# A change to a kernel

A Trainium2 kernel in raw Bass. Each change is traced through the code before it is run; then its result is given, and at the end why.

## The inputs

From the reference program:

~~~python
kernel_name = 'mk_cond_seq_d2_seqx_r2_dc1fb7'
~~~

The reference program's inputs, by name, type and shape:

~~~text
x: float32 [8, 512, 512]
condB_vol: float32 [8]
itok_B_34_63: int32 [8]
fside_Bx16xSxS_0: float32 [8, 16, 512, 512]
mask_Bx1xSxS_bk0: bool [8, 1, 512, 512]
L0_cond_w1: float32 [512, 2048]
L0_cond_b1: float32 [2048]
L0_cond_w2: float32 [2048, 512]
L0_cond_b2: float32 [512]
L0_cond_pd_w: float32 [512, 4]
L0_cond_pd_b: float32 [4]
L0_cond_vqc_w: float32 [2, 4, 3]
L0_cond_pu_w: float32 [4, 512]
L0_cond_pu_b: float32 [512]
L0_cond_q_scale: float32 [1]
L0_cond_ln_g: float32 [512]
L0_cond_ln_b: float32 [512]
L1_cond_W_ada: float32 [512, 1024]
L1_cond_b_ada: float32 [1024]
L1_cond_Wq: float32 [512, 512]
L1_cond_bq: float32 [512]
L1_cond_Wk: float32 [512, 512]
L1_cond_bk: float32 [512]
L1_cond_Wv: float32 [512, 512]
L1_cond_bv: float32 [512]
L1_cond_Wo: float32 [512, 512]
L1_cond_bo: float32 [512]
L1_cond_W1: float32 [512, 2048]
L1_cond_b1: float32 [2048]
L1_cond_W2: float32 [2048, 512]
L1_cond_b2: float32 [512]
L1_cond_g2: float32 [512]
L1_cond_beta2: float32 [512]
~~~

## The kernel

This version passes the check below. Parts that the changes do not touch are left out, as marked.

~~~python
from contextlib import ExitStack
import numpy as np
import concourse.bass as bass
from concourse import mybir
F32 = mybir.dt.float32
F32R = mybir.dt.float32r
BF16 = mybir.dt.bfloat16
U8 = mybir.dt.uint8
I32 = mybir.dt.int32
ALU = mybir.AluOpType
ACT = mybir.ActivationFunctionType
AX = mybir.AxisListType
P = 128
B, S, D, F, H = 8, 512, 512, 2048, 16
HD = D // H
KT = D // P
TT = S // P
FT = F // P
WIRES, LAYERS = 4, 2
DIM = 2 ** WIRES
EPS = 1e-5
PI = float(np.pi)
INV_2PI = float(1 / (2 * np.pi))
ROUND = 1.5 * 2.0 ** 23
# ... lines 25 to 27 left out
PI_BELOW = 3.1415925
MASKED = -3e38
Q_SCALE = float(HD) ** -0.5
DENSE = ["w1", "b1", "w2", "b2"]
def each_batch(eng, body):
    body(0, True, False)
    with eng.Fori(1, B - 1) as b:
        body(b, False, False)
    body(B - 1, False, True)
def rows(t):
    return t.rearrange("(t p) n -> p t n", p=P)
def wait_apart(eng, passed, *waits):
    for sem, value in waits:
        eng.wait_ge(sem, value)
    eng.sem_inc(passed, 1)
class Chain:
    def __init__(self, eng, sem):
        self.eng, self.sem, self.base, self.n = eng, sem, 0, 0
    def at(self, base):
        self.base, self.n = base, 0
    def step(self, ins):
        self.n += 1
        ins.then_inc(self.sem, 1)
    def wait(self):
        self.eng.wait_ge(self.sem, self.base + self.n)
    def __call__(self, ins):
        self.step(ins)
        self.wait()
def setup_stage(nc, keep, t, C, scratch):
    with ExitStack() as ctx:
        sb = lambda n, s, d=F32: ctx.enter_context(nc.sbuf_tensor(n, s, d))
        ps = lambda n: ctx.enter_context(nc.psum_tensor(n, [P, 512], F32))
        sem = lambda n: ctx.enter_context(nc.semaphore(n))
        NE = 2 * KT // 2 * B
        NV = LAYERS * WIRES * DIM + 4
# ... lines 63 to 89 left out
        def _(sp):
            loads = [
                (keep.ident[:, :], C["ident"]), (freq[:, :], C["freqs"]), (voff[:, :], C["voff"]),
                (vcoef[:, :, :], C["vcoef"]), (zs[:, :], C["zsign"]),
                (steps_i[:, :], t["itok_B_34_63"].partition_broadcast(P)),
                (vol[:, :], t["condB_vol"].partition_broadcast(P)),
                (qs[:, :], t["L0_cond_q_scale"].partition_broadcast(P)),
                (vw[:, :], t["L0_cond_vqc_w"].rearrange("l w a -> (l w a)").partition_broadcast(DIM)),
                (puw[:, :], t["L0_cond_pu_w"]),
                (wada[:, :, :], t["L1_cond_W_ada"].rearrange("(k p) n -> p k n", p=P)),
                (bada[:, :], t["L1_cond_b_ada"].partition_broadcast(B)),
            ]
            for dst, src in loads:
                sp.dma_start(dst, src).then_inc(s_in, 16)
            sp.wait_ge(s_rows, 2)
            sp.dma_start(scratch["ada"], ada[:, :]).then_inc(s_out, 16)
            sp.wait_ge(s_out, 16)
        all_in = 16 * 12
        @block.vector
        def _(dve):
            link = Chain(dve, s_chain)
            def reduce_angle(ang, off, turns):
                link(nc.vector.tensor_tensor(turns, ang, off, ALU.add))
                link(nc.vector.tensor_scalar(turns, turns, INV_2PI, None, ALU.mult))
                link(nc.vector.tensor_scalar(turns, turns, ROUND, None, ALU.add))
                link(nc.vector.tensor_scalar(turns, turns, ROUND, None, ALU.subtract))
                for c in (C1, C2, C3):
                    link(nc.vector.scalar_tensor_tensor(ang, turns, -c, ang, ALU.mult, ALU.add))
                link(nc.vector.tensor_tensor(ang, ang, off, ALU.add))
                link(nc.vector.tensor_scalar(ang, ang, PI_BELOW, -PI_BELOW, ALU.min, ALU.max))
            dve.wait_ge(s_in, all_in)
            link(nc.vector.tensor_copy(steps[:, :], steps_i[:, :]))
            link(nc.vector.tensor_scalar(steps[:, :], steps[:, :], 4000.0 / 100.0, None, ALU.mult))
            for k in range(KT):
                link(nc.vector.tensor_scalar(ang[:, k, :], steps[:, :], freq[:, k % 2:k % 2 + 1], None, ALU.mult))
            link(nc.vector.memset(off[:, 0:2, :], 0.0))
            link(nc.vector.memset(off[:, 2:4, :], PI / 2))
            reduce_angle(ang[:, :, :], off[:, :, :], turns[:, :, :])
            n = LAYERS * WIRES * DIM
            theta = vw[:, :].rearrange("p (g a) -> p g a", a=3)[:, :, 1:2].to_broadcast([DIM, LAYERS * WIRES, DIM])
            link(nc.vector.tensor_scalar(vang[:, 0:n].rearrange("p (g b) -> p g b", b=DIM), theta, 0.5, None, ALU.mult))
            for c in range(2):
                link(nc.vector.tensor_tensor(vprod[:, c, :], vcoef[:, c, :], vw[:, :], ALU.mult))
            for c in range(2):
                for d in range(2):
                    link(nc.vector.tensor_reduce(vang[:, n + 2 * c + d:n + 2 * c + d + 1], vprod[:, c, :], AX.X, ALU.add))
            reduce_angle(vang[:, :], voff[:, :], vturn[:, :])
            link(nc.vector.tensor_scalar(keep.take_q[:, :], vol[:, :], 0.5, None, ALU.is_gt))
            link(nc.vector.tensor_scalar(keep.take_f[:, :], keep.take_q[:, :], -1.0, 1.0, ALU.mult, ALU.add))
            link(nc.vector.scalar_tensor_tensor(qs[:, :], qs[:, :], -1.0, qs[:, :], ALU.mult, ALU.max))
            nc.vector.tensor_scalar(keep.q_factor[:, :], keep.take_q[:, :], qs[:, 0:1], None, ALU.mult).then_inc(s_x, 1)
            dve.wait_ge(s_sig, 1)
            nc.vector.tensor_tensor(sig[:, :, :], sig[:, :, :], sine[:, :, :], ALU.mult).then_inc(s_silu, 1)
            dve.wait_ge(s_sin, 2)
            g = vsin[:, 0:n].rearrange("p (l u v b) -> p l u v b", l=LAYERS, u=2, v=2)
            for l in range(LAYERS):
                link(nc.vector.tensor_tensor(pair[:, l, :, :], g[:, l, :, 0, :], g[:, l, :, 1, :], ALU.mult))
            link(nc.vector.tensor_tensor(gates[:, :, :], pair[:, :, 0, :], pair[:, :, 1, :], ALU.mult))
            for c in range(2):
                link(nc.vector.tensor_scalar(rot2[:, c, :], gates[:, 1, :], vsin[:, n + 1 - c:n + 2 - c], None, ALU.mult))
            nc.vector.tensor_copy(gates[:, 0, :], gates[:, 0, :]).then_inc(s_vw, 1)
            dve.wait_ge(s_vmm, 1)
            re, im = ps_v[0:DIM, 0:DIM], ps_v[0:DIM, DIM:2 * DIM]
            sin_b, cos_b = vsin[:, n + 2:n + 3], vsin[:, n + 3:n + 4]
            link(nc.vector.tensor_scalar(part[:, 0, :], im, sin_b, None, ALU.mult))
            link(nc.vector.tensor_scalar(part[:, 1, :], im, cos_b, None, ALU.mult))
            link(nc.vector.scalar_tensor_tensor(keep.circuit[:, 0:DIM], re, cos_b, part[:, 0, :], ALU.mult, ALU.subtract))
            link(nc.vector.scalar_tensor_tensor(keep.circuit[:, DIM:], re, sin_b, part[:, 1, :], ALU.mult, ALU.add))
            dve.wait_ge(s_z, 1)
            link(nc.vector.tensor_copy(keep.zpu[:, :], ps_z[0:2 * DIM, :]))
            dve.wait_ge(s_ada, 1)
            scale = slice(0, D)
            link(nc.vector.tensor_tensor(ada[:, scale], ps_a[0:B, :], bada[:, scale], ALU.add))
            nc.vector.tensor_scalar(ada[:, scale], ada[:, scale], 1.0, None, ALU.add).then_inc(s_rows, 1)
            nc.vector.tensor_tensor(ada[:, D:], ps_b[0:B, :], bada[:, D:], ALU.add).then_inc(s_rows, 1)
        @block.scalar
        def _(act):
            act.wait_ge(s_x, 1)
            nc.scalar.activation(sine[:, :, :], ang[:, :, :], ACT.Sin).then_inc(s_sin, 1)
            nc.scalar.activation(vsin[:, :], vang[:, :], ACT.Sin).then_inc(s_sin, 1)
            act.wait_ge(s_sin, 1)
            nc.scalar.activation(sig[:, :, :], sine[:, :, :], ACT.Sigmoid).then_inc(s_sig, 1)
        @block.tensor
        def _(pe):
            pe.wait_ge(s_silu, 1)
            pe.wait_ge(s_in, all_in)
            for half, bank in ((0, ps_a), (1, ps_b)):
                for k in range(KT):
                    mm = nc.tensor.matmul(bank[0:B, :], sig[:, k, :], wada[:, k, half * D:(half + 1) * D],
                                          start=k == 0, stop=k == KT - 1)
            mm.then_inc(s_ada, 1)
            pe.wait_ge(s_vw, 1)
            nc.tensor.matmul(ps_v[0:DIM, 0:2 * DIM], gates[:, 0, :], rot2[:, :, :].rearrange("p c j -> p (c j)"),
                             start=True, stop=True).then_inc(s_vmm, 1)
            nc.tensor.matmul(ps_z[0:2 * DIM, :], zs[:, :], puw[:, :], start=True, stop=True).then_inc(s_z, 1)
def split_product(pe, out, pairs, last_stop=True):
    n = len(pairs)
    for i, (ah, al, bh, bl) in enumerate(pairs):
        nc_mm = pe.matmul(out, ah, bh, start=i == 0, stop=False)
        nc_mm = pe.matmul(out, al, bh, start=False, stop=False)
        nc_mm = pe.matmul(out, ah, bl, start=False, stop=i == n - 1)
    return nc_mm
def ffn_stage(nc, keep, t, scratch, l0, out):
    L = "L0" if l0 else "L1"
    name = (lambda n: f"L0_cond_{n}") if l0 else (lambda n: f"L1_cond_{n.replace('w', 'W')}")
    w1, b1, w2, b2 = (t[name(n)] for n in ("w1", "b1", "w2", "b2"))
    func = ACT.Gelu if l0 else ACT.Gelu_apprx_sigmoid
    x_src = t["x"] if l0 else scratch["x2"]
    with ExitStack() as ctx:
        sb = lambda n, s, d=F32: ctx.enter_context(nc.sbuf_tensor(f"{L}_{n}", s, d))
        ps = lambda n: ctx.enter_context(nc.psum_tensor(f"{L}_{n}", [P, 512], F32))
        sem = lambda n: ctx.enter_context(nc.semaphore(f"{L}_{n}"))
        w1h, w1l = sb("w1h", [P, KT, F], F32R), sb("w1l", [P, KT, F], F32R)
        w2h, w2l = sb("w2h", [P, FT, D], F32R), sb("w2l", [P, FT, D], F32R)
        xin = sb("xin", [P, TT, D])
        xres = sb("xres", [P, TT, D])
        xth, xtl = sb("xth", [P, KT, S], F32R), sb("xtl", [P, KT, S], F32R)
        hid = [sb(f"hid{i}", [P, S]) for i in range(2)]
        hh = [sb(f"hh{i}", [P, S], F32R) for i in range(2)]
        hl = [sb(f"hl{i}", [P, S], F32R) for i in range(2)]
        b1c = sb("b1c", [P, FT])
        b2r = sb("b2r", [P, D])
        gain, offset = sb("gain", [P, D]), sb("offset", [P, D])
        stat, mv = sb("stat", [P, TT, 6]), sb("mv", [P, TT, 2])
        power, rstd, shift = sb("power", [P, TT]), sb("rstd", [P, TT]), sb("shift", [P, TT])
        turn = [ps(f"turn{i}") for i in range(2)]
        acc = [ps(f"acc{i}") for i in range(TT)]
        consts_in, w_hi, w_lo, power_set = map(sem, ("consts_in", "w_hi", "w_lo", "power_set"))
        w_in = [sem(f"w_in{i}") for i in range(2)]
        x_in, xres_in, stored = map(sem, ("x_in", "xres_in", "stored"))
        turned, xt_hi, xt_lo = map(sem, ("turned", "xt_hi", "xt_lo"))
        h_mm, h_act, h_hi, h_lo, y_mm, y_out = map(sem, ("h_mm", "h_act", "h_hi", "h_lo", "y_mm", "y_out"))
        row_added, n_var, n_rstd, n_shift, normed = map(sem, ("row_added", "n_var", "n_rstd", "n_shift", "normed"))
        gained, affine_done, dve_chain = map(sem, ("gained", "affine_done", "dve_chain"))
        passed_dve, passed_pe = sem("passed_dve"), sem("passed_pe")
        if l0:
            pub_row, row = sb("pub_row", [P, D]), sb("row", [P, D])
            ada_row = sb("ada_row", [P, 2, D])
# ... lines 228 to 239 left out
            pd_set, p_mm, pt_out, p_turned, p_out, p_sig, halved, cs_out, amp_out, amp_turned, ampt_out, state_mm, \
                prob_out, up_mm, up_added, row_set, ada_in = map(sem, (
                    "pd_set", "p_mm", "pt_out", "p_turned", "p_out", "p_sig", "halved", "cs_out", "amp_out", "amp_turned",
                    "ampt_out", "state_mm", "prob_out", "up_mm", "up_added", "row_set", "ada_in"))
        across = lambda n: t[n].partition_broadcast(P)
        consts = [(b1c[:, :], b1.rearrange("(m p) -> p m", p=P)), (b2r[:, :], b2.partition_broadcast(P)),
                  (gain[:, :], across("L0_cond_ln_g" if l0 else "L1_cond_g2")),
                  (offset[:, :], across("L0_cond_ln_b" if l0 else "L1_cond_beta2"))]
        if l0:
            consts += [(pub_row[:, :], across("L0_cond_pu_b")), (pdb[:, :], across("L0_cond_pd_b")),
                       (pdw[:, :, :], t["L0_cond_pd_w"].rearrange("(k p) n -> p k n", p=P))]
        passing = [xin, xres]
        chunks = [(w1[k * P:(k + 1) * P, :].rearrange("p (a n) -> p a n", n=D),
                   w1h[:, k, :].rearrange("p (a n) -> p a n", n=D), w1l[:, k, :].rearrange("p (a n) -> p a n", n=D))
                  for k in range(KT)]
        chunks += [(w2[m * P:(m + TT) * P, :].rearrange("(m p) n -> p m n", p=P), w2h[:, m:m + TT, :], w2l[:, m:m + TT, :])
                   for m in range(0, FT, TT)]
        CH = len(chunks)
        block = ctx.enter_context(nc.Block())
        @block.sync
        def _(sp):
            for dst, src in consts:
                sp.dma_start(dst, src).then_inc(consts_in, 16)
            for c, (src, _, _) in enumerate(chunks):
                if c >= 2:
                    sp.wait_ge(w_lo, c - 1)
                sp.dma_start(passing[c % 2][:, :, :], src).then_inc(w_in[c % 2], 16)
            sp.wait_ge(w_lo, CH - 1)
            sp.dma_start(xin[:, :, :], rows(x_src[0])).then_inc(x_in, 16)
            sp.wait_ge(w_lo, CH)
            def body(b, first, last):
                if not last:
                    sp.wait_ge(turned, b * KT + KT)
                    sp.dma_start(xin[:, :, :], rows(x_src[b + 1])).then_inc(x_in, 16)
                if not first:
                    store(b - 1)
                    sp.wait_ge(stored, b * 16)
                sp.dma_start(xres[:, :, :], rows(x_src[b])).then_inc(xres_in, 16)
                if l0:
                    sp.dma_start(ada_row[:, :, :].rearrange("p a n -> p (a n)"),
                                 scratch["ada"][b].partition_broadcast(P)).then_inc(ada_in, 16)
            def store(b):
                if l0:
                    sp.wait_ge(affine_done, b * 2 * TT + 2 * TT)
                else:
                    sp.wait_ge(y_out, b * TT + TT)
                sp.dma_start(rows(out[b]), xres[:, :, :]).then_inc(stored, 16)
            each_batch(sp, body)
            store(B - 1)
            sp.wait_ge(stored, 16 * B)
        @block.gpsimd
        def _(pool):
            nc.gpsimd.memset(power[:, :], -0.5).then_inc(power_set, 1)
            pool.wait_ge(power_set, 1)
            pool.wait_ge(consts_in, 16 * len(consts))
            def norm(buf, n, g, o):
                pool.wait_ge(n_var, n + 1)
                nc.gpsimd.tensor_tensor(rstd[:, :], mv[:, :, 1], power[:, :], ALU.pow).then_inc(n_rstd, 1)
                for i in range(TT):
                    pool.wait_ge(normed, n * TT + i + 1)
                    nc.gpsimd.tensor_tensor(buf[:, i, :], buf[:, i, :], g, ALU.mult).then_inc(gained, 1)
                    pool.wait_ge(gained, n * TT + i + 1)
                    nc.gpsimd.tensor_tensor(buf[:, i, :], buf[:, i, :], o, ALU.add).then_inc(affine_done, 1)
            def tail(b):
                norm(xres, 2 * b, gain[:, :], offset[:, :])
                pool.wait_ge(ada_in, b * 16 + 16)
                norm(xres, 2 * b + 1, ada_row[:, 0, :], ada_row[:, 1, :])
            def body(b, first, last):
                if l0 and not first:
                    tail(b - 1)
                pool.wait_ge(xres_in, b * 16 + 16)
                if l0:
                    pool.wait_ge(row_set, b + 1)
                for i in range(TT):
                    nc.gpsimd.tensor_tensor(xres[:, i, :], xres[:, i, :], (row if l0 else b2r)[:, :], ALU.add)\
                        .then_inc(row_added, 1)
                if not l0 and not last:
                    norm(xin, b + 1, gain[:, :], offset[:, :])
            if not l0:
                norm(xin, 0, gain[:, :], offset[:, :])
            each_batch(pool, body)
            if l0:
                tail(B - 1)
        @block.scalar
        def _(act):
            for c, (_, hi, _) in enumerate(chunks):
                act.wait_ge(w_in[c % 2], 16 * (c // 2 + 1))
                nc.scalar.activation(hi, passing[c % 2][:, :, :], ACT.Copy).then_inc(w_hi, 1)
            def norm(buf, n):
                act.wait_ge(n_shift, n + 1)
                for i in range(TT):
                    nc.scalar.activation(buf[:, i, :], buf[:, i, :], ACT.Identity, bias=shift[:, i:i + 1],
                                         scale=rstd[:, i:i + 1]).then_inc(normed, 1)
            def turn_out(b):
                for k in range(KT):
                    act.wait_ge(turned, b * KT + k + 1)
                    nc.scalar.activation(xth[:, k, :], turn[k % 2][:, :], ACT.Copy).then_inc(xt_hi, 1)
            def body(b, first, last):
                if l0:
                    act.wait_ge(p_mm, b + 1)
                    nc.scalar.activation(pt[:, :], misc[0][0:2 * WIRES, :], ACT.Copy).then_inc(pt_out, 1)
                for m in range(FT):
                    act.wait_ge(h_mm, b * FT + m + 1)
                    if not (first and m < 2):
                        act.wait_ge(h_lo, b * FT + m - 1)
                    nc.scalar.activation(hid[m % 2][:, :], turn[m % 2][:, :], func, bias=b1c[:, m:m + 1]).then_inc(h_act, 1)
                    if l0 and not first and m == 3:
                        norm(xres, 2 * b - 2)
                    if l0 and not first and m == 7:
                        norm(xres, 2 * b - 1)
                    if l0 and m == 5:
                        act.wait_ge(p_out, b + 1)
                        nc.scalar.activation(angle[:, :, :], angle[:, :, :], ACT.Sigmoid).then_inc(p_sig, 1)
                    if l0 and m == 6:
                        act.wait_ge(halved, b + 1)
                        nc.scalar.activation(cos_sin[:, :, :, :], cos_sin[:, :, :, :], ACT.Sin).then_inc(cs_out, 1)
                    if l0 and m == 10:
                        act.wait_ge(amp_turned, b + 1)
                        nc.scalar.activation(ampt[:, :], misc[0][0:DIM, :], ACT.Copy).then_inc(ampt_out, 1)
                    if l0 and m == 11:
                        act.wait_ge(state_mm, b + 1)
                        nc.scalar.activation(prob[:, :], misc[1][0:2 * DIM, :], ACT.Square).then_inc(prob_out, 1)
                    if not l0 and not last and m == 6:
                        norm(xin, b + 1)
                if not last:
                    turn_out(b + 1)
            if not l0:
                norm(xin, 0)
            turn_out(0)
            each_batch(act, body)
            if l0:
                norm(xres, 2 * B - 2)
                norm(xres, 2 * B - 1)
        @block.vector
        def _(dve):
            link = Chain(dve, dve_chain)
            for c, (_, hi, lo) in enumerate(chunks):
                dve.wait_ge(w_hi, c + 1)
                nc.vector.tensor_tensor(lo, passing[c % 2][:, :, :], hi.bitcast(F32), ALU.subtract).then_inc(w_lo, 1)
            dve.wait_ge(consts_in, 16 * len(consts))
            if l0:
                link(nc.vector.memset(pd_zero[:, :, :], 0.0))
                link(nc.vector.tensor_copy(pd[:, :, :], pd_zero[:, :, :]))
                link(nc.vector.tensor_copy(pd[:, :, 0:WIRES], pdw[:, :, :]))
                nc.vector.tensor_tensor(pd[:, :, WIRES:2 * WIRES], pdw[:, :, :], pd[:, :, 0:WIRES].bitcast(F32),
                                        ALU.subtract).then_inc(pd_set, 1)
            ahead = link.n
            def norm_stats(buf, n):
                for i in range(TT):
                    link.step(nc.vector.bn_stats(stat[:, i, :], buf[:, i, :]))
                wait_apart(dve, passed_dve, (dve_chain, link.base + link.n))
                for i in range(TT):
                    link.step(nc.vector.bn_aggr(mv[:, i, :], stat[:, i, :]))
                link.wait()
                nc.vector.tensor_scalar(mv[:, :, 1], mv[:, :, 1], EPS, None, ALU.add).then_inc(n_var, 1)
            def norm_shift(n):
                dve.wait_ge(n_rstd, n + 1)
                nc.vector.scalar_tensor_tensor(shift[:, :], mv[:, :, 0], -1.0, rstd[:, :], ALU.mult, ALU.mult)\
                    .then_inc(n_shift, 1)
            def turn_out(b):
                for k in range(KT):
                    dve.wait_ge(xt_hi, b * KT + k + 1)
                    nc.vector.tensor_tensor(xtl[:, k, :], turn[k % 2][:, :], xth[:, k, :].bitcast(F32), ALU.subtract)\
                        .then_inc(xt_lo, 1)
            def circuit_row(b, first):
                if not first:
                    dve.wait_ge(row_added, b * TT)
                link(nc.vector.tensor_scalar(row[:, :], b2r[:, :], keep.take_f[:, bass.ds(b, 1)], None, ALU.mult))
                nc.vector.scalar_tensor_tensor(row[:, :], pub_row[:, :], keep.q_factor[:, bass.ds(b, 1)], row[:, :],
                                               ALU.mult, ALU.add).then_inc(row_set, 1)
            def circuit_inputs(b):
                dve.wait_ge(p_turned, b + 1)
# ... lines 412 to 416 left out
            def circuit_angles(b):
                dve.wait_ge(p_sig, b + 1)
                link(nc.vector.tensor_scalar(cos_sin[:, 1, :, :], angle[:, :, :], PI, 0.5, ALU.mult, ALU.mult))
                nc.vector.tensor_scalar(cos_sin[:, 0, :, :], cos_sin[:, 1, :, :], -1.0, PI / 2, ALU.mult, ALU.add)\
                    .then_inc(halved, 1)
# ... lines 422 to 433 left out
            def circuit_add(b, i):
                dve.wait_ge(up_mm, b * TT + i + 1)
                dve.wait_ge(row_added, b * TT + i + 1)
                nc.vector.scalar_tensor_tensor(xres[:, i, :], misc[i % 2][:, :], keep.q_factor[:, bass.ds(b, 1)],
                                               xres[:, i, :], ALU.mult, ALU.add).then_inc(up_added, 1)
            def body(b, first, last):
                if l0:
                    links = 1 + 2 + 1 + 4 + (0 if first else 4 * TT)
                    link.at(ahead if first else ahead + 8 + (b - 1) * (8 + 4 * TT))
                else:
                    links = 0 if last else 2 * TT
                    link.at(ahead + b * 2 * TT + 2 * TT)
                if l0:
                    circuit_row(b, first)
                for m in range(FT):
                    dve.wait_ge(h_act, b * FT + m + 1)
                    if not (first and m < 2):
                        dve.wait_ge(y_mm, b * FT + m - 1)
                    nc.vector.tensor_copy(hh[m % 2][:, :], hid[m % 2][:, :]).then_inc(h_hi, 1)
                    dve.wait_ge(h_hi, b * FT + m + 1)
                    nc.vector.tensor_tensor(hl[m % 2][:, :], hid[m % 2][:, :], hh[m % 2][:, :].bitcast(F32), ALU.subtract)\
                        .then_inc(h_lo, 1)
                    if l0 and not first:
                        if m == 0:
                            dve.wait_ge(y_out, b * TT)
                            norm_stats(xres, 2 * b - 2)
                        if m == 2:
                            norm_shift(2 * b - 2)
                        if m == 5:
                            dve.wait_ge(affine_done, b * 2 * TT - TT)
                            norm_stats(xres, 2 * b - 1)
                        if m == 6:
                            norm_shift(2 * b - 1)
                    if l0:
                        if m == 3:
                            circuit_inputs(b)
                        if m == 5:
                            circuit_angles(b)
                        if m == 7:
                            circuit_amplitudes(b)
                        if m >= 12:
                            circuit_add(b, m - 12)
                    if not l0 and not last:
                        if m == 3:
                            dve.wait_ge(x_in, b * 16 + 32)
                            norm_stats(xin, b + 1)
                        if m == 5:
                            norm_shift(b + 1)
                if not last:
                    turn_out(b + 1)
                dve.wait_ge(y_mm, b * FT + FT)
                for i in range(TT):
                    if l0:
                        dve.wait_ge(up_added, b * TT + i + 1)
                        nc.vector.scalar_tensor_tensor(xres[:, i, :], acc[i][:, :], keep.take_f[:, bass.ds(b, 1)],
                                                       xres[:, i, :], ALU.mult, ALU.add).then_inc(y_out, 1)
                    else:
                        dve.wait_ge(row_added, b * TT + i + 1)
                        nc.vector.tensor_tensor(xres[:, i, :], acc[i][:, :], xres[:, i, :], ALU.add).then_inc(y_out, 1)
                assert link.n == links, (link.n, links)
            if not l0:
                dve.wait_ge(x_in, 16)
                norm_stats(xin, 0)
                norm_shift(0)
            turn_out(0)
            each_batch(dve, body)
            if l0:
                link.at(ahead + 8 + (B - 1) * (8 + 4 * TT))
                dve.wait_ge(y_out, B * TT)
                norm_stats(xres, 2 * B - 2)
                norm_shift(2 * B - 2)
                dve.wait_ge(affine_done, 2 * B * TT - TT)
                norm_stats(xres, 2 * B - 1)
                norm_shift(2 * B - 1)
        @block.tensor
        def _(pe):
            def turn_in(b, k, ahead):
                if k == 0:
                    if l0:
                        pe.wait_ge(x_in, b * 16 + 16)
                    else:
                        pe.wait_ge(affine_done, b * TT + TT)
                if ahead and k < 2:
                    pe.wait_ge(h_act, b * FT - 1 + k)
                if k >= 2:
                    pe.wait_ge(xt_lo, b * KT + k - 1)
                for i in range(TT):
                    mm = pe.transpose(turn[k % 2][:, i * P:(i + 1) * P], xin[:, i, k * P:(k + 1) * P], keep.ident[:, :])
                mm.then_inc(turned, 1)
            def up(b, m, first):
                if m >= 2:
                    pe.wait_ge(h_act, b * FT + m - 1)
                cut = slice(m * P, (m + 1) * P)
                split_product(pe, turn[m % 2][:, :], [(w1h[:, k, cut], w1l[:, k, cut], xth[:, k, :], xtl[:, k, :])
                                                      for k in range(KT)]).then_inc(h_mm, 1)
            def down(b, m, first):
                pe.wait_ge(h_lo, b * FT + m + 1)
                if m == 0 and not first:
                    pe.wait_ge(y_out, b * TT)
                for i in range(TT):
                    cut = slice(i * P, (i + 1) * P)
                    pe.matmul(acc[i][:, :], hh[m % 2][:, cut], w2h[:, m, :], start=m == 0, stop=False)
                    pe.matmul(acc[i][:, :], hl[m % 2][:, cut], w2h[:, m, :], start=False, stop=False)
                    mm = pe.matmul(acc[i][:, :], hh[m % 2][:, cut], w2l[:, m, :], start=False, stop=m == FT - 1)
                mm.then_inc(y_mm, 1)
            def circuit(b, m, first):
                if m == 2:
                    if not first:
                        pe.wait_ge(up_added, b * TT)
                    wait_apart(pe, passed_pe, (pt_out, b + 1))
# ... lines 544 to 564 left out
            def body(b, first, last):
                pe.wait_ge(xt_lo, b * KT + KT)
                if l0:
                    if first:
                        pe.wait_ge(pd_set, 1)
                    else:
                        pe.wait_ge(up_added, b * TT)
                    for k in range(KT):
                        pe.matmul(misc[0][:, :], pd[:, k, :], xth[:, k, :], start=k == 0, stop=False)
                        mm = pe.matmul(misc[0][:, :], pd[:, k, :], xtl[:, k, :], start=False, stop=k == KT - 1)
                    mm.then_inc(p_mm, 1)
                for m in range(FT):
                    up(b, m, first)
                    if m >= 2:
                        down(b, m - 2, first)
                    if l0:
                        circuit(b, m, first)
                for half in range(2):
                    if not last:
                        turn_in(b + 1, 2 * half, True)
                        turn_in(b + 1, 2 * half + 1, True)
                    down(b, FT - 2 + half, first)
            pe.wait_ge(w_lo, CH)
            for k in range(KT):
                turn_in(0, k, False)
            each_batch(pe, body)
def attention_stage(nc, keep, t, scratch):
    UNITS = H * TT
    SLOTS = 8
    ITEMS = 6 * TT
    IT_Q, IT_K, IT_V, IT_C, IT_O = (TT * i for i in range(1, 6))
    VB = TT * H
    ORDER = [4 * (pair // 4 * 2 + i) + pair % 4 for pair in range(H // 2) for i in range(2)]
    PAIR = 2 * TT
    with ExitStack() as ctx:
        sb = lambda n, s, d=F32: ctx.enter_context(nc.sbuf_tensor(f"at_{n}", s, d))
        ps = lambda n: ctx.enter_context(nc.psum_tensor(f"at_{n}", [P, 512], F32))
        sem = lambda n: ctx.enter_context(nc.semaphore(f"at_{n}"))
        weight = {n: (sb(f"w{n}h", [P, KT, D], F32R), sb(f"w{n}l", [P, KT, D], F32R)) for n in "qkvo"}
        xin = sb("xin", [P, TT, D])
        qk = sb("qk", [P, 4, KT, S])
        QH, KH, QL, KL = range(4)
        xres = qk[:, KL, :, :]
# ... lines 608 to 628 left out
        consts_in, w_hi, w_lo, ones_set = map(sem, ("consts_in", "w_hi", "w_lo", "ones_set"))
        w_in = [sem(f"w_in{i}") for i in range(2)]
        x_in, xres_in, stored, mask_in, mask_set = map(sem, ("x_in", "xres_in", "stored", "mask_in", "mask_set"))
# ... lines 632 to 642 left out
        passing = [bias[:, 0:TT, :], bias[:, TT:SLOTS, :]]
        chunks = [(t[f"L1_cond_W{n}"].rearrange("(k p) n -> p k n", p=P), *weight[n]) for n in "qkvo"]
# ... lines 645 to 647 left out
        def _(sp):
            for dst, src in consts:
                sp.dma_start(dst, src).then_inc(consts_in, 16)
            sp.dma_start(xin[:, :, :], rows(scratch["x1"][0])).then_inc(x_in, 16)
            sp.dma_start(mask8[:, :, :], rows(t["mask_Bx1xSxS_bk0"][0, 0])).then_inc(mask_in, 16)
            for c, (src, _, _) in enumerate(chunks):
                if c >= 2:
                    sp.wait_ge(w_lo, c - 1)
                sp.dma_start(passing[c % 2], src).then_inc(w_in[c % 2], 16)
            def load_bias(b, two, first):
                if two >= SLOTS // 2 or not first:
                    sp.wait_ge(turned, b * UNITS + 2 * two + 2 - SLOTS)
                elif two % 2 == 0:
                    sp.wait_ge(w_lo, 3 + two // 2)
                h, u = divmod(2 * two, TT)
                slot = 2 * two % SLOTS
                sp.dma_start(bias[:, slot:slot + 2, :],
                             bias_src[b, ORDER[h], u * P:(u + 2) * P, :].rearrange("(t p) n -> p t n", p=P))\
                    .then_inc(bias_in[two % (SLOTS // 2)], 16)
            def load_stack(b, pair):
                if pair == 0:
                    sp.wait_ge(item_out, b * ITEMS + IT_V)
                if pair >= 2:
                    sp.wait_ge(score_mm, b * UNITS + (pair - 1) * PAIR)
                j, k = ORDER[2 * pair] % 4, ORDER[2 * pair] // 4
                src, to = slice(j * HD, (j + 1) * HD), stack[pair % 2][:, :, :, :].bitcast(F32)
                two = slice(k, k + 2)
                for block, dst, part in ((0, slice(0, 2), slice(QH, KH + 1)), (1, slice(0, 2), slice(QH, KL + 1, KL - QH)),
                                         (2, slice(0, 1), slice(QL, QL + 1)), (2, slice(1, 2), slice(KH, KH + 1)),
                                         (3, slice(0, 2), slice(QL, KL + 1))):
                    sp.dma_start(to[block * HD:(block + 1) * HD, dst, :, :], qk[src, part, two, :])\
                        .then_inc(stack_in[pair % 2], 16)
            def body(b, first, last):
                for two in range(SLOTS // 2):
                    load_bias(b, two, first)
                load_stack(b, 0)
                load_stack(b, 1)
                for two in range(SLOTS // 2, UNITS // 2):
                    load_bias(b, two, first)
                    if two % 4 == 2 and two // 4 + 1 < H // 2:
                        load_stack(b, two // 4 + 1)
                if not last:
                    wait_apart(sp, passed_sp, (mask_set, b + 1))
                    sp.dma_start(mask8[:, :, :], rows(t["mask_Bx1xSxS_bk0"][b + 1, 0])).then_inc(mask_in, 16)
                sp.wait_ge(score_mm, b * UNITS + UNITS)
                sp.dma_start(xres, rows(scratch["x1"][b])).then_inc(xres_in, 16)
                if not last:
                    wait_apart(sp, passed_sp, (item_mm, b * ITEMS + IT_O))
                    sp.dma_start(xin[:, :, :], rows(scratch["x1"][b + 1])).then_inc(x_in, 16)
                sp.wait_ge(item_out, b * ITEMS + ITEMS)
                sp.dma_start(rows(scratch["x2"][b]), xres).then_inc(stored, 16)
            each_batch(sp, body)
            sp.wait_ge(stored, 16 * B)
        @block.gpsimd
        def _(pool):
            pool.wait_ge(consts_in, 16 * len(consts))
            def body(b, first, last):
                pool.wait_ge(mask_set, b + 1)
                for n in range(UNITS):
                    if n % 2 == 0:
                        pair = n // 2
                        pool.wait_ge(bias_in[pair % 4], b * (UNITS // SLOTS * 16) + 16 * (pair // 4 + 1))
                    tile = bias[:, n % SLOTS, :]
                    nc.gpsimd.tensor_tensor(tile, tile, mask[:, n % TT, :], ALU.add).then_inc(masked, 1)
                pool.wait_ge(xres_in, b * 16 + 16)
                for i in range(TT):
                    nc.gpsimd.tensor_tensor(xres[:, i, :], xres[:, i, :], bor[:, :], ALU.add).then_inc(res_ready, 1)
            each_batch(pool, body)
        @block.scalar
        def _(act):
            def split_weights(c):
                act.wait_ge(w_in[c % 2], 16 * (c // 2 + 1))
                nc.scalar.activation(chunks[c][1][:, :, :], passing[c % 2], ACT.Copy).then_inc(w_hi, 1)
            split_weights(0)
            split_weights(1)
            def body(b, first, last):
                def item(i):
                    if first and i in (IT_Q, IT_K):
                        split_weights(i // TT + 1)
                    k = i % TT
                    if i < IT_Q or i >= IT_C:
                        act.wait_ge(item_mm, b * ITEMS + i + 1)
                        nc.scalar.activation(xth[:, k, :], score[k][:, :], ACT.Copy).then_inc(item_hi, 1)
                    else:
                        act.wait_ge(item_flat, b * 3 * TT + i - IT_Q + 1)
                        if i < IT_V:
                            if not first:
                                act.wait_ge(stored, b * 16)
                            dst, src = qk[:, QH if i < IT_K else KH, k, :].bitcast(F32R), flat[k % 2][:, :]
                        else:
                            dst = v_tiles[:, k, :, 0:HD]
                            src = flat[k % 2][:, :].rearrange("p (h d) -> p h d", h=H)
                        nc.scalar.activation(dst, src, ACT.Copy).then_inc(item_hi, 1)
                def exp(n):
                    act.wait_ge(scored, b * UNITS + n + 1)
                    tile = bias[:, n % SLOTS, :]
                    nc.scalar.activation(tile, tile, ACT.Exp, bias=neg_top[:, n % SLOTS:n % SLOTS + 1], scale=-1.0,
                                         accum_out=row_sum[:, n % (4 * TT):n % (4 * TT) + 1])\
                        .then_inc(exped, 1)
                def hi(n):
                    h, u = divmod(n, TT)
                    act.wait_ge(turned, b * UNITS + n + 1)
                    if h >= 2 and u == 0:
                        act.wait_ge(head_mm, b * H + h - 1)
                    nc.scalar.activation(pt_hi[h % 2][:, :, u * P:(u + 1) * P],
                                         turn[n % 2][:, :].rearrange("p (k q) -> p k q", k=KT), ACT.Copy).then_inc(p_hi, 1)
                def head(h):
                    act.wait_ge(head_mm, b * H + h + 1)
                    if h >= 1:
                        act.wait_ge(head_turned, b * H + h)
                    nc.scalar.activation(ctx_flat[:, :], head_ps[:, :], ACT.Copy).then_inc(head_flat, 1)
                for i in range(IT_C):
                    item(i)
                for n in range(UNITS + 8):
                    if n < UNITS:
                        exp(n)
                    if 1 <= n <= UNITS:
                        hi(n - 1)
                    if n >= 7 and (n - 7) % TT == 0 and (n - 7) // TT < H:
                        head((n - 7) // TT)
                for i in range(IT_C, IT_O):
                    item(i)
            each_batch(act, body)
        @block.vector
        def _(dve):
# ... lines 773 to 776 left out
            ahead = link.n
            def split_weights(c):
                _, hi, lo = chunks[c]
                dve.wait_ge(w_hi, c + 1)
                nc.vector.tensor_tensor(lo[:, :, :], passing[c % 2], hi[:, :, :].bitcast(F32), ALU.subtract).then_inc(w_lo, 1)
            split_weights(0)
            split_weights(1)
            def body(b, first, last):
                link.at(ahead + b * 2 * H)
                def item(i):
# ... lines 787 to 795 left out
                    if i >= IT_O:
                        dve.wait_ge(res_ready, b * TT + k + 1)
                        nc.vector.tensor_tensor(xres[:, k, :], score[k][:, :], xres[:, k, :], ALU.add).then_inc(item_out, 1)
                        return
                    tile = flat[k % 2][:, :]
# ... lines 801 to 811 left out
                    else:
                        hi, lo = v_tiles[:, k, :, 0:HD].bitcast(F32), v_tiles[:, k, :, HD:2 * HD]
                        tile = tile.rearrange("p (h d) -> p h d", h=H)
                    nc.vector.tensor_tensor(lo, tile, hi, ALU.subtract).then_inc(item_out, 1)
                def scores(n):
                    slot = n % SLOTS
                    wait_apart(dve, passed_dve, (masked, b * UNITS + n + 1), (score_mm, b * UNITS + n + 1))
                    nc.vector.tensor_tensor_reduce(bias[:, slot, :], score[n % 4][:, :], bias[:, slot, :], -1.0, -MASKED,
                                                   ALU.add, ALU.min, neg_top[:, slot:slot + 1]).then_inc(scored, 1)
                def lo(n):
                    h, u = divmod(n, TT)
                    dve.wait_ge(p_hi, b * UNITS + n + 1)
                    cut = slice(u * P, (u + 1) * P)
                    nc.vector.tensor_tensor(pt_lo[h % 2][:, :, cut], turn[n % 2][:, :].rearrange("p (k q) -> p k q", k=KT),
                                            pt_hi[h % 2][:, :, cut].bitcast(F32), ALU.subtract).then_inc(p_lo, 1)
                def head(h):
                    dve.wait_ge(head_turned, b * H + h + 1)
# ... lines 829 to 832 left out
                    nc.vector.tensor_tensor(xin[:, :, ORDER[h] * HD:(ORDER[h] + 1) * HD], head_sum[:, :, :],
                                            inv_sum[:, :].unsqueeze(2).to_broadcast([P, TT, HD]), ALU.mult).then_inc(head_out, 1)
                dve.wait_ge(mask_in, b * 16 + 16)
                if not first:
                    dve.wait_ge(masked, b * UNITS)
                nc.vector.tensor_scalar(mask[:, :, :], mask8[:, :, :], MASKED, None, ALU.mult).then_inc(mask_set, 1)
                for i in range(IT_C):
                    item(i)
# ... lines 841 to 851 left out
        def _(pe):
            def body(b, first, last):
                def item(i):
                    k = i % TT
                    bank = score[k]
                    if i == 0:
                        pe.wait_ge(x_in, b * 16 + 16)
                        if not first:
                            pe.wait_ge(item_out, b * ITEMS)
# ... lines 861 to 866 left out
                    if first and k == 0 and IT_Q <= i < IT_C or i == IT_O:
                        pe.wait_ge(w_lo, TT if i == IT_O else i // TT)
                    if i < IT_Q or IT_C <= i < IT_O:
                        for j in range(TT):
# ... lines 871 to 882 left out
                def scores(n):
# ... lines 884 to 889 left out
                    pe.matmul(score[n % 4][:, :], stack[pair % 2][:, 0, h % 2, u * P:(u + 1) * P], stack[pair % 2][:, 1, h % 2, :],
                              start=True, stop=True).then_inc(score_mm, 1)
                def turn_unit(n):
                    pe.wait_ge(exped, b * UNITS + n + 1)
# ... lines 894 to 933 left out
class Keep:
    def __init__(self, nc, ctx):
        sb = lambda n, s: ctx.enter_context(nc.sbuf_tensor(n, s, F32))
# ... lines 937 to 942 left out
def build(nc, t, consts, out):
    scratch = {"x1": nc.dram_tensor("x1_scratch", (B, S, D), F32, kind="Internal").ap(),
               "x2": nc.dram_tensor("x2_scratch", (B, S, D), F32, kind="Internal").ap(),
               "ada": nc.dram_tensor("ada_scratch", (B, 2 * D), F32, kind="Internal").ap()}
# ... lines 947 to 987 left out
_INS = ["x", "condB_vol", "itok_B_34_63", "fside_Bx16xSxS_0", "mask_Bx1xSxS_bk0"] + [
# ... lines 989 to 991 left out
def kernel(**inputs):
# ... lines 993 to 996 left out
    for name in _INS:
        a = np.ascontiguousarray(inputs[name])
        arrays[f"in_{name}"] = a
        t[name] = nc.dram_tensor(f"in_{name}", a.shape, mybir.dt.from_np(a.dtype), kind="ExternalInput").ap()
    for name, a in constants().items():
        arrays[f"const_{name}"] = a
        consts[name] = nc.dram_tensor(f"const_{name}", a.shape, mybir.dt.from_np(a.dtype), kind="ExternalInput").ap()
    out = nc.dram_tensor("out", (B, S, D), F32, kind="ExternalOutput").ap()
# ... lines 1005 to 1008 left out
~~~

## The check

Each version is built for the chip and then run in the instruction-level simulator with its race detector on. The run must end, and the outputs must be finite and agree with the reference within bounds. A version can fail by a data race, a semaphore race, a deadlock, NaN or inf, wrong values, a read of memory that it has not written, or a refusal by the build. The simulator fills memory that was never written with NaN and refuses most reads of bytes that still belong to an earlier tile.

## Change 1, to the kernel above

~~~diff
--- before.py
+++ after.py
@@ -203,6 +203,7 @@
         w2h, w2l = sb("w2h", [P, FT, D], F32R), sb("w2l", [P, FT, D], F32R)
         xin = sb("xin", [P, TT, D])
         xres = sb("xres", [P, TT, D])
+        w_pass = sb("w_pass", [P, TT, D])
         xth, xtl = sb("xth", [P, KT, S], F32R), sb("xtl", [P, KT, S], F32R)
         hid = [sb(f"hid{i}", [P, S]) for i in range(2)]
         hh = [sb(f"hh{i}", [P, S], F32R) for i in range(2)]
@@ -248,25 +249,25 @@
         if l0:
             consts += [(pub_row[:, :], across("L0_cond_pu_b")), (pdb[:, :], across("L0_cond_pd_b")),
                        (pdw[:, :, :], t["L0_cond_pd_w"].rearrange("(k p) n -> p k n", p=P))]
-        passing = [xin, xres]
-        chunks = [(w1[k * P:(k + 1) * P, :].rearrange("p (a n) -> p a n", n=D),
-                   w1h[:, k, :].rearrange("p (a n) -> p a n", n=D), w1l[:, k, :].rearrange("p (a n) -> p a n", n=D))
-                  for k in range(KT)]
-        chunks += [(w2[m * P:(m + TT) * P, :].rearrange("(m p) n -> p m n", p=P), w2h[:, m:m + TT, :], w2l[:, m:m + TT, :])
-                   for m in range(0, FT, TT)]
+        passing = [w_pass, xres]
+        chunks = []
+        for m in range(0, FT, TT):
+            cut = slice(m * P, (m + TT) * P)
+            chunks.append((w1.rearrange("(k p) n -> p k n", p=P)[:, :, cut], w1h[:, :, cut], w1l[:, :, cut]))
+            chunks.append((w2[cut, :].rearrange("(m p) n -> p m n", p=P), w2h[:, m:m + TT, :], w2l[:, m:m + TT, :]))
         CH = len(chunks)
+        ALONE = 0 if l0 else 1
         block = ctx.enter_context(nc.Block())
         @block.sync
         def _(sp):
+            sp.dma_start(xin[:, :, :], rows(x_src[0])).then_inc(x_in, 16)
+            sp.dma_start(passing[0][:, :, :], chunks[0][0]).then_inc(w_in[0], 16)
             for dst, src in consts:
                 sp.dma_start(dst, src).then_inc(consts_in, 16)
-            for c, (src, _, _) in enumerate(chunks):
+            for c, (src, _, _) in enumerate(chunks[1:], 1):
                 if c >= 2:
                     sp.wait_ge(w_lo, c - 1)
                 sp.dma_start(passing[c % 2][:, :, :], src).then_inc(w_in[c % 2], 16)
-            sp.wait_ge(w_lo, CH - 1)
-            sp.dma_start(xin[:, :, :], rows(x_src[0])).then_inc(x_in, 16)
-            sp.wait_ge(w_lo, CH)
             def body(b, first, last):
                 if not last:
                     sp.wait_ge(turned, b * KT + KT)
@@ -274,6 +275,8 @@
                 if not first:
                     store(b - 1)
                     sp.wait_ge(stored, b * 16)
+                else:
+                    sp.wait_ge(w_lo, CH)
                 sp.dma_start(xres[:, :, :], rows(x_src[b])).then_inc(xres_in, 16)
                 if l0:
                     sp.dma_start(ada_row[:, :, :].rearrange("p a n -> p (a n)"),
@@ -292,9 +295,12 @@
             nc.gpsimd.memset(power[:, :], -0.5).then_inc(power_set, 1)
             pool.wait_ge(power_set, 1)
             pool.wait_ge(consts_in, 16 * len(consts))
-            def norm(buf, n, g, o):
+            def norm_rstd(n):
                 pool.wait_ge(n_var, n + 1)
                 nc.gpsimd.tensor_tensor(rstd[:, :], mv[:, :, 1], power[:, :], ALU.pow).then_inc(n_rstd, 1)
+            def norm(buf, n, g, o):
+                norm_rstd(n)
+                n = n - ALONE
                 for i in range(TT):
                     pool.wait_ge(normed, n * TT + i + 1)
                     nc.gpsimd.tensor_tensor(buf[:, i, :], buf[:, i, :], g, ALU.mult).then_inc(gained, 1)
@@ -316,15 +322,16 @@
                 if not l0 and not last:
                     norm(xin, b + 1, gain[:, :], offset[:, :])
             if not l0:
-                norm(xin, 0, gain[:, :], offset[:, :])
+                norm_rstd(0)
             each_batch(pool, body)
             if l0:
-                tail(B - 1)
+                norm_rstd(2 * B - 2)
+                norm_rstd(2 * B - 1)
         @block.scalar
         def _(act):
-            for c, (_, hi, _) in enumerate(chunks):
+            def split_weights(c):
                 act.wait_ge(w_in[c % 2], 16 * (c // 2 + 1))
-                nc.scalar.activation(hi, passing[c % 2][:, :, :], ACT.Copy).then_inc(w_hi, 1)
+                nc.scalar.activation(chunks[c][1], passing[c % 2][:, :, :], ACT.Copy).then_inc(w_hi, 1)
             def norm(buf, n):
                 act.wait_ge(n_shift, n + 1)
                 for i in range(TT):
@@ -343,6 +350,8 @@
                     if not (first and m < 2):
                         act.wait_ge(h_lo, b * FT + m - 1)
                     nc.scalar.activation(hid[m % 2][:, :], turn[m % 2][:, :], func, bias=b1c[:, m:m + 1]).then_inc(h_act, 1)
+                    if first and m < CH - 2:
+                        split_weights(m + 2)
                     if l0 and not first and m == 3:
                         norm(xres, 2 * b - 2)
                     if l0 and not first and m == 7:
@@ -363,19 +372,13 @@
                         norm(xin, b + 1)
                 if not last:
                     turn_out(b + 1)
-            if not l0:
-                norm(xin, 0)
+            split_weights(0)
+            split_weights(1)
             turn_out(0)
             each_batch(act, body)
-            if l0:
-                norm(xres, 2 * B - 2)
-                norm(xres, 2 * B - 1)
         @block.vector
         def _(dve):
             link = Chain(dve, dve_chain)
-            for c, (_, hi, lo) in enumerate(chunks):
-                dve.wait_ge(w_hi, c + 1)
-                nc.vector.tensor_tensor(lo, passing[c % 2][:, :, :], hi.bitcast(F32), ALU.subtract).then_inc(w_lo, 1)
             dve.wait_ge(consts_in, 16 * len(consts))
             if l0:
                 link(nc.vector.memset(pd_zero[:, :, :], 0.0))
@@ -383,7 +386,10 @@
                 link(nc.vector.tensor_copy(pd[:, :, 0:WIRES], pdw[:, :, :]))
                 nc.vector.tensor_tensor(pd[:, :, WIRES:2 * WIRES], pdw[:, :, :], pd[:, :, 0:WIRES].bitcast(F32),
                                         ALU.subtract).then_inc(pd_set, 1)
-            ahead = link.n
+            def split_weights(c):
+                _, hi, lo = chunks[c]
+                dve.wait_ge(w_hi, c + 1)
+                nc.vector.tensor_tensor(lo, passing[c % 2][:, :, :], hi.bitcast(F32), ALU.subtract).then_inc(w_lo, 1)
             def norm_stats(buf, n):
                 for i in range(TT):
                     link.step(nc.vector.bn_stats(stat[:, i, :], buf[:, i, :]))
@@ -396,6 +402,18 @@
                 dve.wait_ge(n_rstd, n + 1)
                 nc.vector.scalar_tensor_tensor(shift[:, :], mv[:, :, 0], -1.0, rstd[:, :], ALU.mult, ALU.mult)\
                     .then_inc(n_shift, 1)
+            def norm_alone(buf, n, g, o, written):
+                norm_stats(buf, n)
+                for i in range(TT):
+                    link.step(nc.vector.scalar_tensor_tensor(buf[:, i, :], buf[:, i, :], mv[:, i, 0:1], g,
+                                                             ALU.subtract, ALU.mult))
+                dve.wait_ge(n_rstd, n + 1)
+                link.wait()
+                for i in range(TT):
+                    nc.vector.scalar_tensor_tensor(buf[:, i, :], buf[:, i, :], rstd[:, i:i + 1], o,
+                                                   ALU.mult, ALU.add).then_inc(affine_done, 1)
+                if not written:
+                    dve.wait_ge(affine_done, n * TT + TT)
             def turn_out(b):
                 for k in range(KT):
                     dve.wait_ge(xt_hi, b * KT + k + 1)
@@ -442,7 +460,7 @@
                     link.at(ahead if first else ahead + 8 + (b - 1) * (8 + 4 * TT))
                 else:
                     links = 0 if last else 2 * TT
-                    link.at(ahead + b * 2 * TT + 2 * TT)
+                    link.at(ahead + b * 2 * TT)
                 if l0:
                     circuit_row(b, first)
                 for m in range(FT):
@@ -453,6 +471,8 @@
                     dve.wait_ge(h_hi, b * FT + m + 1)
                     nc.vector.tensor_tensor(hl[m % 2][:, :], hid[m % 2][:, :], hh[m % 2][:, :].bitcast(F32), ALU.subtract)\
                         .then_inc(h_lo, 1)
+                    if first and m < CH - 2:
+                        split_weights(m + 2)
                     if l0 and not first:
                         if m == 0:
                             dve.wait_ge(y_out, b * TT)
@@ -493,18 +513,18 @@
                 assert link.n == links, (link.n, links)
             if not l0:
                 dve.wait_ge(x_in, 16)
-                norm_stats(xin, 0)
-                norm_shift(0)
+                norm_alone(xin, 0, gain[:, :], offset[:, :], True)
+            ahead = link.n
+            split_weights(0)
+            split_weights(1)
             turn_out(0)
             each_batch(dve, body)
             if l0:
                 link.at(ahead + 8 + (B - 1) * (8 + 4 * TT))
                 dve.wait_ge(y_out, B * TT)
-                norm_stats(xres, 2 * B - 2)
-                norm_shift(2 * B - 2)
-                dve.wait_ge(affine_done, 2 * B * TT - TT)
-                norm_stats(xres, 2 * B - 1)
-                norm_shift(2 * B - 1)
+                norm_alone(xres, 2 * B - 2, gain[:, :], offset[:, :], False)
+                dve.wait_ge(ada_in, B * 16)
+                norm_alone(xres, 2 * B - 1, ada_row[:, 0, :], ada_row[:, 1, :], True)
         @block.tensor
         def _(pe):
             def turn_in(b, k, ahead):
@@ -521,12 +541,16 @@
                     mm = pe.transpose(turn[k % 2][:, i * P:(i + 1) * P], xin[:, i, k * P:(k + 1) * P], keep.ident[:, :])
                 mm.then_inc(turned, 1)
             def up(b, m, first):
+                if first and m % TT == 0:
+                    pe.wait_ge(w_lo, m // TT * 2 + 1)
                 if m >= 2:
                     pe.wait_ge(h_act, b * FT + m - 1)
                 cut = slice(m * P, (m + 1) * P)
                 split_product(pe, turn[m % 2][:, :], [(w1h[:, k, cut], w1l[:, k, cut], xth[:, k, :], xtl[:, k, :])
                                                       for k in range(KT)]).then_inc(h_mm, 1)
             def down(b, m, first):
+                if first and m % TT == 0:
+                    pe.wait_ge(w_lo, m // TT * 2 + 2)
                 pe.wait_ge(h_lo, b * FT + m + 1)
                 if m == 0 and not first:
                     pe.wait_ge(y_out, b * TT)
@@ -584,7 +608,6 @@
                         turn_in(b + 1, 2 * half, True)
                         turn_in(b + 1, 2 * half + 1, True)
                     down(b, FT - 2 + half, first)
-            pe.wait_ge(w_lo, CH)
             for k in range(KT):
                 turn_in(0, k, False)
             each_batch(pe, body)
~~~

### Trace

1. The diff, hunk by hunk.
 - New SBUF buffer `w_pass` [P, TT, D] fp32, 8 KiB per partition. `passing` becomes `[w_pass, xres]`.
 - `chunks` now alternates a w1 column block (four k tiles by 512 columns) with a w2 block. CH stays 8. `ALONE` is 0 for L0 and 1 for L1.
 - sync: `xin` batch 0 and chunk 0 load first, then the constants, then chunks 1..7. The wait `w_lo >= CH` moves before the first `xres` load.
 - gpsimd: `norm_rstd` is split out, and `n = n - ALONE` applies to `normed` and `gained`. The L1 prologue and L0 tail do only the rstd.
 - scalar: `split_weights(c)` is spread over the first batch. `norm(xin, 0)` and the two last L0 norms are removed.
 - vector: the same spreading, new `norm_alone`, `ahead` taken later, L1 `link.at(ahead + b * 2 * TT)`.
 - tensor: per-block waits on `w_lo` in `up` and `down` replace the one wait for CH.

2. Space and shapes. The source `w1.rearrange(...)[:, :, cut]` is [128, 4, 512], as are `passing[c % 2]`, `w1h[:, :, cut]` and the w2 slices. Weights take 128 KiB, `xin`+`xres`+`w_pass` 24, `xth`/`xtl` 16, the hid/hh/hl pairs 12. The L0 tensors in lines 228 to 239 are left out, so the total cannot be formed and no refusal is shown.

3. Does the PE read weights before they are split? `up(0)` waits `w_lo >= 1` (chunk 0, w1 columns 0..511), and `down(0)` waits `>= 2`. `up(4)` waits 3, `down(4)` 4, `up(8)` 5, `down(8)` 6, `up(12)` 7, `down(12)` 8. Each count names the right chunk, and `w_lo` follows `w_hi`. The reads are covered.

4. Can the spread splitting stall? Splits 0 and 1 come before `turn_out(0)`, and chunk m+2 is split at step m, for m = 0..5. SP loads chunk c after `w_lo >= c-1`. Chunk 2 needs 1, already met, and is split at m=0 before `up(4)` needs 3. In L1 at m=3 the DVE waits `x_in >= 32`. SP must first issue chunk 7, which needs `w_lo >= 6`, the split of chunk 5. That split stands before the norm code in the same m=3 step. Then `turned >= 4` is met, and the load is issued. No cycle there.

5. Does `xres` get overwritten while it still carries weights? Odd chunks use it. The first `xres` load waits `w_lo >= 8`, and each subtract follows the Act copy through `w_hi`. Pool waits `xres_in`. `xin` is no longer a passing buffer, so the early load touches nothing shared. This closes.

6. Constants. Act reads `b1c` without its own wait. DVE waits `consts_in` before `turn_out(0)`; `xt_lo` leads to PE `up`, `h_mm`, then Act's `func`. That chain orders the read.

7. L0 tail. Pool has raised `affine_done` to 7*8 = 56 after tails 0..6. `norm_alone(xres, 14)` adds 4 and waits `14*4+4 = 60`; the next brings 64, and `store(7)` waits `7*8+8 = 64`. SP saw 56 in `store(6)` before loading batch 7, which leads through `xres_in` and `row_added` to the DVE, so increments by two engines are ordered. Inside `norm_alone`, `mv[:, i, 0:1]` was waited after `bn_aggr`. The EPS add writes only column 1. The Trainium skill warns that DRAIN does not make same-engine read-after-write safe, but `link.wait()` stands between the in-place centring and the scaling by `rstd`. Pool's `norm_rstd(15)` waits `n_var >= 16`, raised after `affine_done >= 60`, so `rstd` is not replaced while being read. `ada_row` is covered by `ada_in >= 128`.

8. Chain counts. L0: `ahead` is 3; body 0 has 8 links, later ones 24, and the tail base is 3+8+7*24. L1: `norm_alone` makes 4+4+4 = 12 steps, so `ahead` = 12, and batch b starts at 12+8b. The printed counts agree.

9. L1 counts affected by the removed prologue, one semaphore at a time.
 - `n_var`: `norm_stats(xin, 0)` still increments it to 1; the next norm gives 2, and Pool waits `n + 1` = 2. Agrees.
 - `n_rstd`: `norm_rstd(0)` gives 1; the next gives 2, and `norm_shift(1)` waits 2. Agrees.
 - `affine_done`: DVE adds 4; PE waits `b*TT+TT`. Agrees.
 - `normed`, `gained`: nobody increments them for norm 0, and Pool subtracts `ALONE`, so norm 1 waits 1..4. Agrees.
 - `n_shift`: does anything still increment it for norm 0? The old `norm_shift(0)` did. `norm_alone` never touches `n_shift`. Act's norm still says `act.wait_ge(n_shift, n + 1)`, and its call is still `norm(xin, b + 1)`.

10. The L1 first batch by hand. DVE at m=5 runs `norm_shift(1)`, so `n_shift` goes from 0 to 1. Act at m=6 issues `h_act` for m=6 (value 7), then `norm(xin, 1)` waits `n_shift >= 2`. The next increment is `norm_shift(2)` in DVE batch 1 at m=5. DVE at m=7 of batch 0 waits `h_act >= 8`, which Act issues only after its norm. PE stops too, because later `up` and `down` steps need `h_act` and `h_lo`. Pool waits `normed >= 1`, and SP waits `y_out`. No engine can add the missing unit.

11. Does L0 meet the same stall earlier? Its first use is `norm(xres, 0)` in batch 1, waiting 1, after `norm_shift(0)` at m=2; `norm(xres, 1)` waits 2 after the one at m=6. The counts agree, and the removed last norms were the last users. L0 should finish, and attention is untouched.

12. Weighing. The weight, `xres`, chain and L0 tail accesses close by the quoted waits. The left-out lines leave only the space sum open. The `n_shift` shortfall of one is certain on every schedule in the L1 stage, and it ends with Act waiting for 2 while the semaphore stands at 1. The forecast is a hang.

Verdict before the run: it deadlocks (chance of passing: 3 in 100).

### Result

The version deadlocked.

~~~text
DeadlockException: Deadlock detected!
simulate(): machine quiescent with 52 timeline(s) still parked — deadlock:
  core 0 I-10420: parked on SemWait { wait: SyncWait { sync_type: semaphore, id: 215, ant_name: Some("L1_normed"), wait_mode: sem_ge_imm, wait_value: Some(1), wait_reg: None }, receive_overhead_ns: 35 }
  core 0 I-10532: parked on SemWait { wait: SyncWait { sync_type: semaphore, id: 214, ant_name: Some("L1_n_shift"), wait_mode: sem_ge_imm, wait_value: Some(2), wait_reg: None }, receive_overhead_ns: 8 }
[cut]
~~~

## Trying a fix

Steps 9 and 10 found this fault. In the message, cut after two entries, `L1_n_shift` at 2 matches Act's wait in `norm(xin, 1)`, and `L1_normed` at 1 matches Pool's. A repair can apply `ALONE` to Act's wait too, as Pool's waits on `normed` and `gained` already do.

~~~diff
--- before.py
+++ after.py
@@ -334,5 +334,5 @@
                 nc.scalar.activation(chunks[c][1], passing[c % 2][:, :, :], ACT.Copy).then_inc(w_hi, 1)
             def norm(buf, n):
-                act.wait_ge(n_shift, n + 1)
+                act.wait_ge(n_shift, n + 1 - ALONE)
                 for i in range(TT):
                     nc.scalar.activation(buf[:, i, :], buf[:, i, :], ACT.Identity, bias=shift[:, i:i + 1],
~~~

In L1, norm n now waits for n, which is what `norm_shift(n)` leaves once norm 0 no longer counts; L0 keeps n + 1. Act then raises `normed` for Pool, and Pool's `affine_done` reaches 8 for batch 1. The patch adds no memory. The risk is a race or wrong value in L1 after the old stall, which the first run never reached; the printed waits on `xin`, `mv` and `rstd` order those accesses, so a pass is likely. Chance of passing: 92 in 100.

The patched version passed the check.

The run confirms that L1 gets past its old stall and that the outputs agree; it does not test each hunk alone, and the patched version was not run on a chip. The patch cures the fault: it corrects one threshold, adds no order, and gives up no overlap and no part of the change. An `n_shift` increment by the DVE for norm 0, in L1 only, would be another place to mend.

## Why change 1 failed

The deciding rule is in the code: `n_shift` counts executed `norm_shift` calls, so each wait on it has to ask for the calls made up to its own norm. Before the change, `norm_shift(0)` in the L1 prologue supplied the first unit. A chip would hang too (not run): the Trainium skill's page on debugging hangs lists an unsatisfiable set of semaphore waits as a cause.

The trace in hindsight. The forecast was right, by the true cause. Step 9 decided it by listing who increments `n_shift`, and step 10 ran the numbers.

Step 10 has one false item: "SP waits `y_out`". In L1 batch 1, SP first meets `sp.wait_ge(turned, b * KT + KT)`, that is `turned` >= 8. The value is 4, because PE stops at `up(9)` of batch 0, the tenth `up` step, which needs `h_act` 8, before `turn_in(1, 0, True)`. SP therefore never reaches the `y_out` wait.

Step 2 left the space total open because of left-out lines. The failing version reached the simulator, so the build accepted it. The patched version completes the check with the weight splitting and L0 tail unchanged, which supports steps 3 to 8 and 11 in the simulator only.

To carry over. When one instance of a repeated stage is moved to another routine, list every semaphore the old instance incremented and check each remaining wait threshold, in every engine, against the new count. Here `normed` and `gained` were shifted by `ALONE`, but the `n_shift` wait was not.
